# A change to a kernel

A Trainium2 kernel in raw Bass. Each change is traced through the code before it is run; then its result is given, and at the end why.

## The inputs

The reference program's inputs, by name, type and shape:

~~~text
x: float32 [16, 64, 128, 128]
L0_conv_weight: float32 [64, 64, 3, 3]
L1_conv_dictionary: float32 [1024, 512]
~~~

## The kernel

This version passes the check below. Parts that the changes do not touch are left out, as marked.

~~~python
import numpy as np
import concourse.bass as bass
from concourse import mybir
from contextlib import ExitStack
F32 = mybir.dt.float32
F16 = mybir.dt.float16
BF16 = mybir.dt.bfloat16
U32 = mybir.dt.uint32
ALU = mybir.AluOpType
ACT = mybir.ActivationFunctionType
AX = mybir.AxisListType
P = 128
CIN = 64
W = 128
PAIRS = 64
# ... lines 16 to 19 left out
ATOMS = 512
NA = ATOMS // P
KMAX = 5
T = 4
GROUPS = 2
TILES = T * GROUPS
# ... lines 26 to 31 stand in the diff
SLOTS = GROUPS * KMAX * T
GN_EPS = 1e-5
# ... lines 34 to 66 stand in the diff
    ctx = ExitStack()
    with ctx:
        def sb(name, shape, dt=F32):
            return ctx.enter_context(nc.sbuf_tensor(name, shape, dt))
        def sem(name):
            return ctx.enter_context(nc.semaphore(name))
        xa = [sb(f"xa{n}", [P, PAIRS + 2, W]) for n in range(2)]
        xn = sb("xn", [P, XN_RING, CP + 1, W + 2])
        z = sb("z", [P, 2, 2, PATCH, P])
        dn = sb("dn", [P, ND, ATOMS])
# ... lines 77 to 80 left out
        hot = sb("hot", [P, T, ATOMS], BF16)
        mask = sb("mask", [P, T, ATOMS], F16)
        ce = sb("ce", [P, KMAX, ATOMS])
        ct = sb("ct", [P, NA, T * P])
        junk = sb("junk", [P, 4, ATOMS], BF16)
        count = sb("count", [P, ATOMS], F16)
        ident = sb("ident", [P, P])
        avg = sb("avg", [P, P])
        top8 = sb("top8", [P, T, 8])
        idx8 = sb("idx8", [P, T, 8], U32)
        which = sb("which", [P, GROUPS, KMAX, T])
        hsel = sb("hsel", [P, GROUPS, KMAX, T])
        v = sb("v", [P, GROUPS, KMAX, KMAX, T])
        rd = sb("rd", [P, GROUPS, KMAX, T])
        nl = sb("nl", [P, GROUPS, KMAX, KMAX, T])
        na = sb("na", [P, GROUPS, KMAX, T])
        sq = sb("sq", [P, KMAX, T])
# ... lines 98 to 106 stand in the diff
        gen_ps = [ctx.enter_context(nc.psum_tensor(f"gen_ps{n}", [P, ATOMS], F32)) for n in range(2)]
        ct_ps = ctx.enter_context(nc.psum_tensor("ct_ps", [P, NA, P], F32))
        score = [ctx.enter_context(nc.psum_tensor(f"score{n}", [P, ATOMS], F32)) for n in range(2)]
        st_ps = ctx.enter_context(nc.psum_tensor("st_ps", [P, ATOMS], F32))
        setup(nc, ctx, sem, w_taps, atoms, ident_in, avg_in, gram, dn, dt_, wc, h, u, count, ident, avg,
              rd, gen_ps, ct_ps, st_ps)
        x_loaded = [sem(f"x_loaded{q}") for q in range(QUARTERS)]
        x_edge = [sem(f"x_edge{n}") for n in range(2)]
        vector_passed = sem("vector_passed")
# ... lines 116 to 122 stand in the diff
        xn_ready = sem("xn_ready")
        conv_done = sem("conv_done")
        x1_ready = sem("x1_ready")
        x1_stats = sem("x1_stats")
# ... lines 127 to 129 left out
        h_updated = sem("h_updated")
        h_masked = sem("h_masked")
        score_ready = sem("score_ready")
        top_found = sem("top_found")
# ... lines 134 to 142 stand in the diff
        ce_turned = sem("ce_turned")
        ct_ready = sem("ct_ready")
        recon_done = sem("recon_done")
# ... lines 146 to 163 stand in the diff
            if loop:
                return True, True, True
            return i < images, 1 <= i <= images, i >= 2
        block = ctx.enter_context(nc.Block())
        @block.sync
        def _(sp):
            for q in range(QUARTERS):
                loaded(sp, q, 0, 0)
            sp.wait_ge(x_edge[0], 16)
            for q in range(QUARTERS // 2):
                sp.wait_ge(x_loaded[q], 16)
                loaded(sp, q, 1, 1)
            def stop_until(sem_, value):
                sp.wait_ge(sem_, value)
                sp.sem_inc(sync_passed, 1)
            def period(i, par, loop=False):
                own, b, p = parts(i, loop)
# ... lines 181 to 187 stand in the diff
                        if p:
                            stop_until(out_stored[q], at(i, 16, -16))
                        elif i == 1:
                            stop_until(x_loaded[q], 16)
                            if q == QUARTERS - 1:
                                stop_until(x_edge[1], 16)
                        if not (isinstance(i, int) and i == 0):
                            loaded(sp, q, i, par)
# ... lines 196 to 202 stand in the diff
                            stop_until(out_stored[q], at(i, 16, 0))
                            loaded(sp, q, i + 1, 1 - par)
# ... lines 205 to 251 stand in the diff
                    act.wait_ge(gn_step, at(img, 2 * GN_STEPS, 2 * GN_STEPS))
                    if not (isinstance(img, int) and img == 0 and t < 2):
                        act.wait_ge(corr_done, at(img, TILES, t - 1))
                    for ph in range(2):
                        rows = xa[q][:, 1 + t * TP + ph:1 + (t + 1) * TP:2, :]
                        last = act.activation(z[:, t % 2, ph].rearrange("p j (h w) -> p h w j", h=TP // 2),
                                              rows.rearrange("p h (w j) -> p h w j", j=PATCH), ACT.Identity,
                                              scale=fac[q][:, 1, 0:1], bias=fac[q][:, 1, 1:2])
                    last.then_inc(z_ready, 1)
                elif kind == "h":
                    t, = a
                    img = i - 1 if t >= T else i
                    act.wait_ge(corr_done, at(img, TILES, t + 1))
                    if not (isinstance(img, int) and img == 0):
                        act.wait_ge(picked, at(img, GROUPS * PICKS, (t // T + 1) * PICKS - GROUPS * PICKS))
                    act.activation(h[:, t, :], gen_ps[t % 2][:], ACT.Copy).then_inc(h_ready, 1)
                elif kind == "xn":
                    c, = a
                    if c == 0:
                        act.wait_ge(gn_step, at(i, 2 * GN_STEPS, GN_STEPS))
                        for n in range(2):
                            act.wait_ge(x_edge[n], at(i, 16, 16))
                    if not (isinstance(i, int) and i == 0 and c < XN_RING):
                        act.wait_ge(conv_done, at(i, CHUNKS, c - XN_RING + 1))
                    for tau in range(2):
                        src = 1 - tau
                        ps_, pd = slice(64 * src, 64 * src + 64), slice(64 * tau, 64 * tau + 64)
                        rows = slice(c * CP + tau, c * CP + tau + CP + 1)
                        sc, bi = fac[par][ps_, 0, 0:1], fac[par][ps_, 0, 1:2]
                        act.activation(xn[pd, c % XN_RING, :, 1:W + 1], xa[par][ps_, rows, :], ACT.Identity,
                                       scale=sc, bias=bi)
                        for to, of in ((0, W - 1), (W + 1, 0)):
# ... lines 284 to 295 stand in the diff
                    if b:
                        if k > 0:
                            act.wait_ge(h_masked, at(img, LATER, (g * (KMAX - 1) + k - 1) * T + t + 1))
                        else:
                            act.wait_ge(h_ready, at(img, TILES, g * T + t + 1))
                        if not (isinstance(img, int) and img == 0 and s < 2):
# ... lines 302 to 354 stand in the diff
                        .rearrange("p h (w j) -> p j h w", j=PATCH)[:, pj]
# ... lines 356 to 378 stand in the diff
                else:
                    stop_until(gn_root, at(i, 2, n + 1))
                    dve.reciprocal(gsc[:, 5:6], gsc[:, 4:5]).then_inc(gn_step, 1)
                    after(6)
                    dve.tensor_tensor(gsc[:, 6:7], gsc[:, 3:4], gsc[:, 5:6], ALU.mult).then_inc(gn_step, 1)
                    after(7)
                    dve.tensor_scalar(gsc[:, 7:8], gsc[:, 6:7], gsc[:, 4:5], 0.5, ALU.add, ALU.mult)\
                        .then_inc(gn_step, 1)
                    after(8)
                    dve.reciprocal(fac[par][:, n, 0:1], gsc[:, 7:8]).then_inc(gn_step, 1)
                    after(9)
                    dve.tensor_scalar(fac[par][:, n, 1:2], gsc[:, 0:1], -1.0, fac[par][:, n, 0:1], ALU.mult, ALU.mult)\
                        .then_inc(gn_step, 1)
            def pursuit_step(img, g, k, between):
                base = (g * KMAX + k) * T
                later = (g * (KMAX - 1) + k - 1) * T
                picks = g * PICKS + T * sum(1 + j for j in range(k))
                def search(t):
                    n = base + t
                    stop_until(score_ready, at(img, SLOTS, n + 1))
                    dve.max(top8[:, t, :], score[n % 2][:]).then_inc(top_found, 1)
                def locate(t):
                    n = base + t
                    if k:
                        dve.wait_ge(row_loaded[t], at(img, 16 * GROUPS * (KMAX - 1), 16 * (g * (KMAX - 1) + k)))
                    stop_until(top_found, at(img, SLOTS, n + 1))
# ... lines 405 to 419 stand in the diff
                            out=junk[:, n % 4, :], in0=h[:, g * T + t, :] if j < 0 else u[:, t, j, :],
                            in1=hot[:, t, :], scale=1.0, scalar=0.0, op0=ALU.mult, op1=ALU.add,
# ... lines 422 to 430 stand in the diff
                        one_hot(t - 1)
                    locate(t)
                    if t > 0:
                        between(base + t - 1)
                        pick(t - 1)
                one_hot(T - 1)
# ... lines 437 to 483 stand in the diff
                done = g * ALG + (1 if k == 0 else 6 * k)
                dve.wait_ge(alg_step, at(img, GROUPS * ALG, done))
                for j in range(k):
                    for t in range(T):
                        if j == 0:
                            dve.wait_ge(row_loaded[t], at(img, 16 * GROUPS * (KMAX - 1), 16 * (g * (KMAX - 1) + k + 1)))
                        else:
                            dve.wait_ge(row_step, at(img, GROUPS * ROWS, rows + (j - 1) * T + t + 1))
                        dve.scalar_tensor_tensor(u[:, t, k, :], u[:, t, j, :], nl[:, g, k, j, t:t + 1], u[:, t, k, :],
                                                 ALU.mult, ALU.add).then_inc(row_step, 1)
                for t in range(T):
                    if k == 0:
                        dve.wait_ge(row_loaded[t], at(img, 16 * GROUPS * (KMAX - 1), 16 * (g * (KMAX - 1) + 1)))
                    else:
                        dve.wait_ge(row_step, at(img, GROUPS * ROWS, rows + (k - 1) * T + t + 1))
                    hh = h[:, g * T + t, :]
# ... lines 500 to 510 stand in the diff
                            for t in range(T):
# ... lines 512 to 525 stand in the diff
            def turn(img, g):
                for t in range(T):
                    n = g * T + t
                    for j in range(KMAX):
                        pe.wait_ge(ce_ready, at(img, TILES * KMAX, n * KMAX + j + 1))
                        if j == 0 and not (isinstance(img, int) and img == 0 and n == 0):
                            pe.wait_ge(ct_ready, at(img, TILES, n))
                        for a in range(NA):
                            last = pe.matmul(ct_ps[:, a, :], ce[:, j, a * P:(a + 1) * P], ident[:], is_transpose=True,
                                             start=(j == 0 and a == 0), stop=(j == KMAX - 1), skip_group_check=True)
                        last.then_inc(ce_turned, 1)
            def recon(img, g):
                for d in range(ND):
                    if d == 0:
                        pe.wait_ge(ct_ready, at(img, TILES, (g + 1) * T))
                    if d < 2:
                        after = img + 1 if g else img
                        pe.wait_ge(h_ready, at(after, TILES, (T if g else TILES) - 1 + d)
                                   if not (isinstance(after, int) and after >= images) else at(images - 1, TILES, TILES))
                    else:
                        pe.wait_ge(recon_added, at(img, GROUPS * ND, g * ND + d - 1))
# ... lines 547 to 549 left out
            def correlate(img, half):
                for t in range(half * T, half * T + T):
                    pe.wait_ge(z_ready, at(img, TILES, t + 1))
                    if t % T >= 2:
                        pe.wait_ge(h_ready, at(img, TILES, t - 1))
                    elif not (isinstance(img, int) and img == 0):
                        pe.wait_ge(recon_added, at(img, GROUPS * ND, (1 + half) * ND - GROUPS * ND - 1 + t % T))
                    elif half:
                        pe.wait_ge(h_ready, t - 1)
                    for d in range(ND):
                        last = pe.matmul(gen_ps[t % 2][:], z[:, t % 2, d // PATCH, d % PATCH, :], dn[:, d, :],
                                         start=(d == 0), stop=(d == ND - 1))
# ... lines 562 to 568 stand in the diff
                for c in range(CHUNKS):
                    pe.wait_ge(xn_ready, at(i, CHUNKS, c + 1))
                    if not (isinstance(i, int) and i == 0 and c < 2):
                        pe.wait_ge(x1_ready, at(i, CHUNKS, c - 1))
                    for m in range(2 * TAPS):
                        rows, tap = divmod(m, TAPS)
                        last = pe.matmul(conv_ps[c % 2][:], wc[:, m, :], xn[:, c % XN_RING, rows:rows + CP, tap:tap + W],
                                         start=(m == 0), stop=(m == 2 * TAPS - 1))
                    last.then_inc(conv_done, 1)
# ... lines 578 to 583 stand in the diff
                if own:
                    average(i, 0)
                    convolve(i)
                if b:
                    turn(i - 1, 0)
                if own:
                    average(i, 1)
                if b:
# ... lines 592 to 599 stand in the diff
    atoms_in = sem("atoms_in")
# ... lines 601 to 615 left out
    with nc.Block() as block:
        @block.sync
        def _(sp):
            sp.dma_start(dn[:], atoms).then_inc(atoms_in, 16)
            sp.dma_start(ident[:], ident_in).then_inc(consts_in, 16)
            sp.dma_start(avg[:], avg_in).then_inc(consts_in, 16)
            sp.wait_ge(cleared, 1)
# ... lines 623 to 629 left out
            sp.wait_ge(taps_in, 16 * 6)
            for a in range(NA):
                sp.wait_ge(gram_copied, 2 * a + 2)
                sp.dma_start(gram[a * P:(a + 1) * P, :], u[:, a, 0, :]).then_inc(gram_out, 16)
            sp.wait_ge(gram_out, 16 * NA)
        @block.gpsimd
        def _(pool):
# ... lines 637 to 640 left out
        def _(act):
            act.wait_ge(atoms_in, 16)
            for d in range(ND):
                act.activation(u[:, d // 2, d % 2, :], dn[:, d, :], ACT.Square).then_inc(squared, 1)
            act.wait_ge(summed, 1)
            act.activation(h[:, 0, :], st_ps[:], ACT.Sqrt).then_inc(rooted, 1)
            for n in range(2 * NA):
                act.wait_ge(turned, n + 1)
                a, half = divmod(n, 2)
                act.activation(dt_[:, a, half * 4:half * 4 + 4, :], ct_ps[:], ACT.Copy).then_inc(turned_copied, 1)
        @block.vector
        def _(dve):
# ... lines 653 to 658 left out
            dve.reciprocal(h[:, 2, :], h[:, 1, :]).then_inc(inverse, 1)
# ... lines 660 to 678 left out
        def _(pe):
# ... lines 680 to 721 left out
~~~

## The check

Each version is built for the chip and then run in the instruction-level simulator with its race detector on. The run must end, and the outputs must be finite and agree with the reference within bounds. A version can fail by a data race, a semaphore race, a deadlock, NaN or inf, wrong values, a read of memory that it has not written, or a refusal by the build. The simulator fills memory that was never written with NaN and refuses most reads of bytes that still belong to an earlier tile. The race detector takes semaphore waits and drains, with what follows from them, as order. Queue order serves between TensorE's matmuls and transposes, except in the row-tile case below; on another engine it does not order a compute instruction's write after an earlier compute instruction's read, whatever the distance. It also counts as data races, when nothing orders them, two engines on one PSUM bank and 32-partition quadrant, reads included; two matmuls from different row tiles of one tiling mode into one bank and quadrant; and two Pool instructions in which different Q7 cores both read or both write the same 16 partitions, the cores being counted from each operand's start partition. A wait on an engine's compute instruction covers its earlier compute instructions. Most reads of SBUF or PSUM bytes last written under another tensor's name are refused, padding included.

## Change 1, to the kernel above

~~~diff
--- before.py
+++ after.py
@@ -26,6 +26,8 @@
 TP = PAIRS // TILES
 CP = 4
 CHUNKS = PAIRS // CP
+SWEEP = 8
+SUMS = 2 * (PAIRS // SWEEP) + 2
 QUARTERS = 4
 QP = PAIRS // QUARTERS
 XN_RING = 4
@@ -34,33 +36,57 @@
 NORM_EPS = 1e-10
 DIAG_EPS = 1e-5
 GN_STEPS = 10
-PICKS = T * sum(1 + k for k in range(KMAX))
+PICKS = T * (sum(1 + k for k in range(KMAX - 1)) + 1)
 ROWS = T * sum(range(KMAX - 1))
-ALG = 1 + 6 * (KMAX - 1) - 1 + 1 + 2 * (KMAX - 1)
+ALG = 1 + 6 * (KMAX - 2) - 1
+SOLVE = 6 + 1 + 2 * (KMAX - 1)
 VECTOR_PLAN = {
-    1: [("ra", 1, 0), ("xs", 0)], 2: [("xs", 1), ("ra", 1, 1)], 3: [("ra", 1, 2), ("ra", 1, 3)],
-    4: [("ra", 1, 4), ("ra", 1, 5)], 5: [("ra", 1, 6)], 6: [("ra", 1, 7)],
-    9: [("xs", 2)], 10: [("xs", 3), ("gn", 0, 0)], 11: [("gn", 0, 1), ("gn", 0, 2)],
-    13: [("ca", 0), ("ca", 1)], 14: [("ca", 2), ("ca", 3)], 15: [("ca", 4)], 16: [("ca", 5), ("ca", 6)],
-    17: [("ca", 7), ("ca", 8)], 18: [("ca", 9)], 19: [("ca", 10)], 21: [("ca", 11)],
-    22: [("ca", 12)], 23: [("ca", 13)], 24: [("ca", 14)],
-    25: [("ca", 15), ("ce", 0, 0), ("zs",), ("gn", 1, 0)], 26: [("ce", 0, 1), ("ce", 0, 2)],
+    0: [("co", 1), ("ce", 1, 0), ("ce", 1, 1)], 1: [("ce", 1, 2)],
+    2: [("ce", 1, 3), ("ra", 1, 0), ("ra", 1, 1)], 3: [("ra", 1, 2)], 4: [("ra", 1, 3), ("ra", 1, 4)],
+    5: [("ra", 1, 5), ("ra", 1, 6)], 6: [("ra", 1, 7)], 11: [("gn", 0, 1), ("gn", 0, 2)],
+    13: [("ca", 0), ("ca", 1)], 14: [("ca", 2), ("ca", 3), ("zs", 0), ("zs", 1)], 15: [("ca", 4), ("zs", 2)],
+    16: [("ca", 5), ("ca", 6), ("zs", 3), ("zs", 4)], 17: [("ca", 7), ("ca", 8), ("zs", 5), ("zs", 6)],
+    18: [("ca", 9), ("zs", 7), ("zs", 8)], 19: [("ca", 10), ("zs", 9)], 21: [("ca", 11), ("zs", 10), ("co", 0)],
+    22: [("ca", 12), ("zs", 11)], 23: [("ca", 13), ("zs", 12)], 24: [("ca", 14), ("zs", 13)],
+    25: [("ca", 15), ("zs", 14), ("ce", 0, 0), ("zs", 15), ("gn", 1, 0)], 26: [("ce", 0, 1), ("ce", 0, 2)],
     27: [("ce", 0, 3), ("gn", 1, 1)], 28: [("gn", 1, 2)], 29: [("ra", 0, 0)], 30: [("ra", 0, 1), ("ra", 0, 2)],
     31: [("ra", 0, 3)], 32: [("ra", 0, 4), ("ra", 0, 5)], 33: [("ra", 0, 6)], 34: [("ra", 0, 7)],
 }
+POOL_PLAN = {
+    0: [("vp", 1, 3)], 16: [("vp", 0, 0)], 17: [("vp", 0, 1)], 18: [("vp", 0, 2)], 19: [("vp", 0, 3)],
+    37: [("vp", 1, 0)], 38: [("vp", 1, 1)], 39: [("vp", 1, 2)],
+}
 SCALAR_PLAN = {
-    0: [("ct", 1, 2)], 1: [("ct", 1, 3)],
-    3: [("z", 4)], 4: [("z", 5)], 7: [("h", 4), ("z", 6)], 8: [("h", 5), ("z", 7)], 9: [("h", 6)], 10: [("h", 7)],
-    11: [("rt", 0)], 12: [("xn", 0), ("xn", 1), ("xn", 2)], 13: [("xn", 3), ("xn", 4)], 14: [("xn", 5), ("xn", 6)],
-    15: [("xn", 7)], 16: [("xn", 8), ("xn", 9)], 17: [("xn", 10)], 18: [("xn", 11), ("xn", 12)],
-    20: [("xn", 13)], 22: [("xn", 14)], 23: [("xn", 15)],
-    26: [("ct", 0, 0)], 27: [("ct", 0, 1), ("ct", 0, 2)], 28: [("ct", 0, 3), ("rt", 1)],
-    30: [("z", 0)], 31: [("z", 1)], 35: [("h", 0), ("z", 2)], 36: [("h", 1), ("z", 3)],
-    37: [("h", 2)], 38: [("h", 3)],
+    0: [("vs", 1, 2), ("vs", 1, 3)], 1: [("sm", 0), ("ct", 1, 0)], 2: [("ct", 1, 1), ("ct", 1, 2)],
+    3: [("ct", 1, 3), ("z", 4)], 4: [("z", 5), ("sm", 1)], 7: [("h", 4), ("z", 6)],
+    8: [("h", 5), ("z", 7), ("sm", 2)], 9: [("h", 6), ("sm", 3), ("me",), ("sv", 0)],
+    10: [("h", 7), ("sv", 1), ("sv", 2), ("sv", 3), ("va",)], 11: [("rt", 0)],
+    12: [("xn", 0), ("xn", 1), ("xn", 2)], 13: [("xn", 3), ("xn", 4)], 14: [("xn", 5), ("xn", 6)],
+    15: [("xn", 7)], 16: [("xn", 8), ("xn", 9)], 17: [("vs", 0, 0), ("xn", 10)],
+    18: [("vs", 0, 1), ("xn", 11), ("xn", 12)], 19: [("vs", 0, 2)], 20: [("xn", 13), ("vs", 0, 3)],
+    22: [("xn", 14)], 23: [("xn", 15)], 26: [("ct", 0, 0)], 27: [("ct", 0, 1), ("ct", 0, 2)],
+    28: [("ct", 0, 3), ("rt", 1)], 30: [("z", 0)], 31: [("z", 1)], 35: [("h", 0), ("z", 2)],
+    36: [("h", 1), ("z", 3)], 37: [("h", 2)], 38: [("h", 3), ("vs", 1, 0)], 39: [("vs", 1, 1)],
 }
-OWN = ("xs", "ca", "zs", "gn", "xn", "rt")
+OWN = ("sm", "me", "sv", "va", "ca", "zs", "gn", "xn", "rt")
+def lag(what, s):
+    kind, n = what[0], what[-1]
+    if kind in OWN or (kind in "zh" and n < T):
+        return 0
+    return 2 if kind not in "zh" and what[1] == 1 and s < SLOTS // 2 else 1
+class Image:
+    def __init__(self, turn, n):
+        self.turn, self.n = turn, n
+    def __sub__(self, less):
+        return Image(self.turn, self.n - less)
+    def __add__(self, more):
+        return Image(self.turn, self.n + more)
+def number(image):
+    return image if isinstance(image, int) else image.turn * 2 + image.n
 def at(image, per_image, n):
-    return image * per_image + n
+    if isinstance(image, int):
+        return image * per_image + n
+    return image.turn * (2 * per_image) + (image.n * per_image + n)
 def preact_conv_pursuit(nc, x, w_taps, atoms, ident_in, avg_in, out):
     images = x.shape[0]
     gram = nc.dram_tensor("gram_rows", (ATOMS, ATOMS), F32).ap()
@@ -98,9 +124,15 @@
         ss = sb("ss", [P, T])
         dd = sb("dd", [P, T])
         xc = sb("xc", [P, GROUPS, KMAX, T])
+        sq_last = sb("sq_last", [P, KMAX - 1, T])
+        ss_last = sb("ss_last", [P, T])
+        dd_last = sb("dd_last", [P, T])
         tmp = sb("tmp", [P, KMAX, T])
-        bn = [sb(f"bn{n}", [P, CHUNKS, 6]) for n in range(2)]
-        mv = sb("mv", [P, 2])
+        bn = sb("bn", [P, CHUNKS, 6])
+        mv = sb("mv", [P, 2, 2])
+        minus_mean = sb("minus_mean", [P, 1])
+        sums = sb("sums", [P, 2, PAIRS // SWEEP])
+        junk_sums = sb("junk_sums", [P, SWEEP, W], BF16)
         gsc = sb("gsc", [P, 8])
         fac = [sb(f"fac{n}", [P, 2, 2]) for n in range(2)]
         conv_ps = [ctx.enter_context(nc.psum_tensor(f"conv_ps{n}", [P, CP, W], F32)) for n in range(2)]
@@ -116,7 +148,7 @@
         pool_passed = sem("pool_passed")
         sync_passed = sem("sync_passed")
         out_stored = [sem(f"out_stored{q}") for q in range(QUARTERS)]
-        x_stats = sem("x_stats")
+        x_sums = sem("x_sums")
         gn_step = sem("gn_step")
         gn_sum = sem("gn_sum")
         gn_root = sem("gn_root")
@@ -134,9 +166,13 @@
         atom_found = sem("atom_found")
         which_ready = sem("which_ready")
         hot_ready = sem("hot_ready")
+        mask_started = sem("mask_started")
         mask_ready = sem("mask_ready")
         picked = sem("picked")
         alg_step = sem("alg_step")
+        v_product = sem("v_product")
+        v_summed = sem("v_summed")
+        solve_step = sem("solve_step")
         row_step = sem("row_step")
         row_loaded = [sem(f"row_loaded{t}") for t in range(T)]
         ce_ready = sem("ce_ready")
@@ -146,18 +182,18 @@
         recon_added = sem("recon_added")
         LATER = SLOTS - GROUPS * T
         def loaded(eng, q, image, par):
-            eng.dma_start(xa[par][:, 1 + q * QP:1 + (q + 1) * QP, :], x[image][:, q * QP:(q + 1) * QP, :])\
+            eng.dma_start(xa[par][:, 1 + q * QP:1 + (q + 1) * QP, :], x[number(image)][:, q * QP:(q + 1) * QP, :])\
                 .then_inc(x_loaded[q], 16)
             if q == 0:
-                eng.dma_start(xa[par][:, PAIRS + 1, :], x[image][:, 0, :]).then_inc(x_edge[0], 16)
+                eng.dma_start(xa[par][:, PAIRS + 1, :], x[number(image)][:, 0, :]).then_inc(x_edge[0], 16)
             if q == QUARTERS - 1:
-                eng.dma_start(xa[par][:, 0, :], x[image][:, PAIRS - 1, :]).then_inc(x_edge[1], 16)
+                eng.dma_start(xa[par][:, 0, :], x[number(image)][:, PAIRS - 1, :]).then_inc(x_edge[1], 16)
         def periods(eng, period):
             period(0, 0)
             period(1, 1)
             with eng.Fori(0, (images - 2) // 2) as j:
-                period(j * 2 + 2, 0, True)
-                period(j * 2 + 3, 1, True)
+                period(Image(j, 2), 0, True)
+                period(Image(j, 3), 1, True)
             period(images, 0)
             period(images + 1, 1)
         def parts(i, loop):
@@ -181,7 +217,7 @@
                 if p:
                     stop_until(recon_added, at(i, 2 * ND, -2 * ND))
                     for q in (2, 3):
-                        sp.dma_start(out[i - 2][:, q * QP:(q + 1) * QP, :], xa[par][:, 1 + q * QP:1 + (q + 1) * QP, :])\
+                        sp.dma_start(out[number(i - 2)][:, q * QP:(q + 1) * QP, :], xa[par][:, 1 + q * QP:1 + (q + 1) * QP, :])\
                             .then_inc(out_stored[q], 16)
                 if own:
                     for q in (2, 3):
@@ -196,7 +232,7 @@
                 if b:
                     stop_until(recon_added, at(i, 2 * ND, -ND))
                     for q in (0, 1):
-                        sp.dma_start(out[i - 1][:, q * QP:(q + 1) * QP, :],
+                        sp.dma_start(out[number(i - 1)][:, q * QP:(q + 1) * QP, :],
                                      xa[1 - par][:, 1 + q * QP:1 + (q + 1) * QP, :]).then_inc(out_stored[q], 16)
                     if loop or i + 1 < images:
                         for q in (0, 1):
@@ -205,47 +241,72 @@
             period(0, 0)
             period(1, 1)
             with sp.Fori(0, (images - 4) // 2) as j:
-                period(j * 2 + 2, 0, True)
-                period(j * 2 + 3, 1, True)
+                period(Image(j, 2), 0, True)
+                period(Image(j, 3), 1, True)
             for i in range(images - 2, images + 2):
                 period(i, i % 2)
             for q in range(QUARTERS):
                 sp.wait_ge(out_stored[q], 16 * images)
         @block.gpsimd
         def _(pool):
+            def stop_until(sem_, value):
+                pool.wait_ge(sem_, value)
+                pool.sem_inc(pool_passed, 1)
+            def extra(what, i, par, back):
+                kind, *a = what
+                if kind == "vp":
+                    g, t = a
+                    pool.wait_ge(hot_ready, at(i - back, SLOTS, (g * KMAX + KMAX - 1) * T + t + 1))
+                    for j in range(KMAX - 1):
+                        pool.tensor_tensor(u[:, t, j, :], u[:, t, j, :], hot[:, t, :], ALU.mult).then_inc(v_product, 1)
             def period(i, par, loop=False):
-                _, b, _ = parts(i, loop)
-                if not b:
-                    return
+                here = own, b, p = parts(i, loop)
                 img = i - 1
                 for g in range(GROUPS):
                     for k in range(KMAX):
+                        for t in range(T if b and k > 0 else 0):
+                            n = (g * (KMAX - 1) + k - 1) * T + t
+                            pool.wait_ge(h_updated, at(img, LATER, n + 1))
+                            if k > 1:
+                                pool.wait_ge(mask_ready, at(img, TILES * (KMAX - 2),
+                                                            (g * (KMAX - 2) + k - 2) * T + t + 1))
+                            pool.tensor_tensor(h[:, g * T + t, :], h[:, g * T + t, :], mask[:, t, :], ALU.mult)\
+                                .then_inc(h_masked, 1)
                         for t in range(T):
-                            if k > 0:
-                                n = (g * (KMAX - 1) + k - 1) * T + t
-                                pool.wait_ge(h_updated, at(img, LATER, n + 1))
-                                pool.tensor_tensor(h[:, g * T + t, :], h[:, g * T + t, :], mask[:, t, :], ALU.mult)\
-                                    .then_inc(h_masked, 1)
-                        for t in range(T if k < KMAX - 1 else 0):
                             n = (g * KMAX + k) * T + t
-                            pool.wait_ge(atom_found, at(img, SLOTS, n + 1))
-                            pool.sem_inc(pool_passed, 1)
-                            pool.indirect_dma_start(u[:, t, k, :], None, gram,
-                                                    bass.IndirectOffsetOnAxis(ap=idx8[:, t, 0:1], axis=0))\
-                                .then_inc(row_loaded[t], 16)
+                            if b and k < KMAX - 1:
+                                stop_until(atom_found, at(img, SLOTS, n + 1))
+                                if k == 0 and not (isinstance(img, int) and img == 0 and g == 0):
+                                    stop_until(v_summed, at(img, TILES * (KMAX - 1), (g * T + t + 1 - T) * (KMAX - 1)))
+                                pool.indirect_dma_start(u[:, t, k, :], None, gram,
+                                                        bass.IndirectOffsetOnAxis(ap=idx8[:, t, 0:1], axis=0))\
+                                    .then_inc(row_loaded[t], 16)
+                            if b and 0 < k < KMAX - 1:
+                                pool.wait_ge(hot_ready, at(img, SLOTS, n + 1))
+                                pool.tensor_tensor(mask[:, t, :], mask[:, t, :], hot[:, t, :], ALU.subtract)\
+                                    .then_inc(mask_ready, 1)
+                            for what in POOL_PLAN.get(n, ()):
+                                if here[lag(what, n)]:
+                                    extra(what, i, par, lag(what, n))
             periods(pool, period)
         @block.scalar
         def _(act):
-            def extra(what, i, par):
+            def extra(what, i, par, back):
                 kind, *a = what
                 if kind == "ct":
                     g, t = a
-                    img = i - 2 if g and t >= 2 else i - 1
+                    img = i - back
                     n = g * T + t
                     act.wait_ge(ce_turned, at(img, TILES * KMAX, (n + 1) * KMAX))
                     if not (isinstance(img, int) and img == 0 and g == 0):
                         act.wait_ge(recon_done, at(img, GROUPS * ND, g * ND))
                     act.activation(ct[:, :, t * P:(t + 1) * P], ct_ps[:], ACT.Copy).then_inc(ct_ready, 1)
+                elif kind == "vs":
+                    g, t = a
+                    for j in range(KMAX - 1):
+                        act.wait_ge(v_product, at(i - back, TILES * (KMAX - 1), (g * T + t) * (KMAX - 1) + j + 1))
+                        act.activation(u[:, t, j, :], u[:, t, j, :], ACT.Copy,
+                                       accum_out=v[:, g, KMAX - 1, j, t:t + 1]).then_inc(v_summed, 1)
                 elif kind == "z":
                     t, = a
                     img, q = (i - 1, 1 - par) if t >= T else (i, par)
@@ -284,12 +345,35 @@
                             last = act.activation(xn[pd, c % XN_RING, :, to:to + 1],
                                                   xa[par][ps_, rows, of:of + 1], ACT.Identity, scale=sc, bias=bi)
                     last.then_inc(xn_ready, 1)
+                elif kind in ("sm", "sv"):
+                    q, = a
+                    sweep = kind == "sv"
+                    act.wait_ge(x_loaded[q], at(i, 16, 16))
+                    for n in range(q * QP // SWEEP, (q + 1) * QP // SWEEP):
+                        m = sweep * (PAIRS // SWEEP + 2) + n
+                        if m or not isinstance(i, int) or i:
+                            act.wait_ge(x_sums, at(i, SUMS, m))
+                        act.activation(junk_sums[:], xa[par][:, 1 + n * SWEEP:1 + (n + 1) * SWEEP, :],
+                                       ACT.Square if sweep else ACT.Identity,
+                                       bias=minus_mean[:, 0:1] if sweep else 0.0,
+                                       accum_out=sums[:, sweep, n:n + 1]).then_inc(x_sums, 1)
+                elif kind == "me":
+                    n = PAIRS // SWEEP
+                    for dst, scale in ((minus_mean[:, 0:1], -1.0 / (PAIRS * W)), (mv[:, 0, 0:1], 1.0 / (PAIRS * W))):
+                        act.wait_ge(x_sums, at(i, SUMS, n))
+                        act.activation(junk_sums[:, 0, 0:PAIRS // SWEEP], sums[:, 0, :], ACT.Identity, scale=scale,
+                                       accum_out=dst).then_inc(x_sums, 1)
+                        n += 1
+                elif kind == "va":
+                    act.wait_ge(x_sums, at(i, SUMS, SUMS))
+                    act.activation(junk_sums[:, 0, 0:PAIRS // SWEEP], sums[:, 1, :], ACT.Identity, scale=1.0 / (PAIRS * W),
+                                   accum_out=mv[:, 0, 1:2]).then_inc(gn_step, 1)
                 elif kind == "rt":
                     n, = a
                     act.wait_ge(gn_step, at(i, 2 * GN_STEPS, n * GN_STEPS + 5))
                     act.activation(gsc[:, 4:5], gsc[:, 3:4], ACT.Sqrt).then_inc(gn_root, 1)
             def period(i, par, loop=False):
-                own, b, p = parts(i, loop)
+                here = own, b, p = parts(i, loop)
                 img = i - 1
                 for s in range(SLOTS):
                     g, k, t = s // (KMAX * T), s // T % KMAX, s % T
@@ -302,53 +386,25 @@
                             act.wait_ge(atom_found, at(img, SLOTS, s - 1))
                         act.activation(score[s % 2][:], h[:, g * T + t, :], ACT.Abs).then_inc(score_ready, 1)
                     for what in SCALAR_PLAN.get(s, ()):
-                        first = what[0] in OWN or (what[0] in "zh" and what[1] < T)
-                        second = what[0] in "zh" and what[1] >= T or what[0] == "ct" and what[1] == 0
-                        if own if first else b if second else p:
-                            extra(what, i, par)
-                if b:
-                    for t in (0, 1):
-                        extra(("ct", 1, t), i, par)
+                        if here[lag(what, s)]:
+                            extra(what, i, par, lag(what, s))
             periods(act, period)
         @block.vector
         def _(dve):
             def stop_until(sem_, value):
                 dve.wait_ge(sem_, value)
                 dve.sem_inc(vector_passed, 1)
-            def extra(what, i, par):
+            def extra(what, i, par, back):
                 kind, *a = what
-                if kind == "xs":
-                    q, = a
-                    dve.wait_ge(x_loaded[q], at(i, 16, 16))
-                    for c in range(q * CHUNKS // QUARTERS, (q + 1) * CHUNKS // QUARTERS):
-                        dve.bn_stats(bn[0][:, c, :], xa[par][:, 1 + c * CP:1 + (c + 1) * CP, :]).then_inc(x_stats, 1)
-                elif kind == "ca":
+                if kind == "ca":
                     c, = a
                     dve.wait_ge(conv_done, at(i, CHUNKS, c + 1))
                     dve.wait_ge(xn_ready, at(i, CHUNKS, min(c + 2, CHUNKS)))
                     dst = xa[par][:, 1 + c * CP:1 + (c + 1) * CP, :]
                     dve.tensor_tensor(dst, conv_ps[c % 2][:], dst, ALU.add).then_inc(x1_ready, 1)
-                    if c > 0:
-                        x1_stat(i, par, c - 1)
-                elif kind == "zs":
-                    x1_stat(i, par, CHUNKS - 1)
-                elif kind == "gn":
-                    gn_part(i, par, *a)
-                elif kind == "ce":
-                    g, t = a
-                    img = i - 1
-                    n = g * T + t
-                    for j in range(KMAX):
-                        if t == 0 and j == 0:
-                            dve.wait_ge(which_ready, at(img, GROUPS * KMAX, (g + 1) * KMAX))
-                            dve.wait_ge(alg_step, at(img, GROUPS * ALG, (g + 1) * ALG))
-                        if not (isinstance(img, int) and img == 0 and n == 0):
-                            dve.wait_ge(ce_turned, at(img, TILES * KMAX, (n - 1) * KMAX + j + 1))
-                        dve.tensor_scalar(ce[:, j, :], count[:], which[:, g, j, t:t + 1], xc[:, g, j, t:t + 1],
-                                          ALU.is_equal, ALU.mult).then_inc(ce_ready, 1)
                 elif kind == "ra":
                     g, d = a
-                    img, q = (i - 2, par) if g else (i - 1, 1 - par)
+                    img, q = i - back, par if back == 2 else 1 - par
                     ph, pj = divmod(d, PATCH)
                     half = PAIRS // GROUPS
                     dst = xa[q][:, 1 + g * half + ph:1 + (g + 1) * half:2, :]\
@@ -356,23 +412,41 @@
                     dve.wait_ge(recon_done, at(img, GROUPS * ND, g * ND + d + 1))
                     dve.tensor_tensor(dst, gen_ps[d % 2][:].rearrange("p (h w) -> p h w", h=half // 2), dst, ALU.add)\
                         .then_inc(recon_added, 1)
+                elif kind == "zs":
+                    x1_stat(i, par, *a)
+                elif kind == "gn":
+                    gn_part(i, par, *a)
+                elif kind == "co":
+                    coefficients(i - back, *a)
+                elif kind == "ce":
+                    g, t = a
+                    img = i - back
+                    n = g * T + t
+                    for j in range(KMAX):
+                        if t == 0 and j == 0:
+                            dve.wait_ge(which_ready, at(img, GROUPS * KMAX, (g + 1) * KMAX))
+                            dve.wait_ge(solve_step, at(img, GROUPS * SOLVE, (g + 1) * SOLVE))
+                        if not (isinstance(img, int) and img == 0 and n == 0):
+                            dve.wait_ge(ce_turned, at(img, TILES * KMAX, (n - 1) * KMAX + j + 1))
+                        dve.tensor_scalar(ce[:, j, :], count[:], which[:, g, j, t:t + 1], xc[:, g, j, t:t + 1],
+                                          ALU.is_equal, ALU.mult).then_inc(ce_ready, 1)
             def x1_stat(i, par, c):
                 stop_until(x1_ready, at(i, CHUNKS, c + 1))
-                dve.bn_stats(bn[1][:, c, :], xa[par][:, 1 + c * CP:1 + (c + 1) * CP, :]).then_inc(x1_stats, 1)
+                dve.bn_stats(bn[:, c, :], xa[par][:, 1 + c * CP:1 + (c + 1) * CP, :]).then_inc(x1_stats, 1)
             def gn_part(i, par, n, part):
                 base = n * GN_STEPS
                 def after(step):
                     dve.wait_ge(gn_step, at(i, 2 * GN_STEPS, base + step))
                 if part == 0:
-                    stop_until(x1_stats if n else x_stats, at(i, CHUNKS, CHUNKS))
-                    dve.bn_aggr(mv[:], bn[n][:].rearrange("p c s -> p (c s)")).then_inc(gn_step, 1)
+                    stop_until(x1_stats, at(i, CHUNKS, CHUNKS))
+                    dve.bn_aggr(mv[:, 1, :], bn[:].rearrange("p c s -> p (c s)")).then_inc(gn_step, 1)
                 elif part == 1:
                     dve.wait_ge(gn_sum, at(i, 4, 2 * n + 1))
                     dve.tensor_copy(gsc[:, 0:1], st_ps[:, 0:1]).then_inc(gn_step, 1)
                     after(2)
-                    dve.tensor_tensor(gsc[:, 1:2], mv[:, 0:1], gsc[:, 0:1], ALU.subtract).then_inc(gn_step, 1)
+                    dve.tensor_tensor(gsc[:, 1:2], mv[:, n, 0:1], gsc[:, 0:1], ALU.subtract).then_inc(gn_step, 1)
                     after(3)
-                    dve.scalar_tensor_tensor(gsc[:, 2:3], gsc[:, 1:2], gsc[:, 1:2], mv[:, 1:2], ALU.mult, ALU.add)\
+                    dve.scalar_tensor_tensor(gsc[:, 2:3], gsc[:, 1:2], gsc[:, 1:2], mv[:, n, 1:2], ALU.mult, ALU.add)\
                         .then_inc(gn_step, 1)
                     dve.wait_ge(gn_sum, at(i, 4, 2 * n + 2))
                     dve.tensor_scalar(gsc[:, 3:4], st_ps[:, 1:2], GN_EPS, None, ALU.add).then_inc(gn_step, 1)
@@ -405,15 +479,18 @@
                     dve.max_index(idx8[:, t, :], top8[:, t, :], score[n % 2][:]).then_inc(atom_found, 1)
                 def one_hot(t):
                     dve.wait_ge(atom_found, at(img, SLOTS, base + t + 1))
+                    if k == 0 and not (isinstance(img, int) and img == 0 and g == 0):
+                        dve.wait_ge(v_product, at(img, TILES * (KMAX - 1), (g * T + t + 1 - T) * (KMAX - 1)))
                     dve.tensor_scalar(hot[:, t, :], count[:], idx8[:, t, 0:1], None, ALU.is_equal)\
                         .then_inc(hot_ready, 1)
                     if k == 0:
                         dve.tensor_scalar(mask[:, t, :], count[:], idx8[:, t, 0:1], None, ALU.not_equal)\
-                            .then_inc(mask_ready, 1)
+                            .then_inc(mask_started, 1)
                 def pick(t):
-                    n = picks + t * (k + 1)
+                    count_here = k + 1 if k < KMAX - 1 else 1
+                    n = picks + t * count_here
                     dve.wait_ge(hot_ready, at(img, SLOTS, base + t + 1))
-                    for j in range(-1, k):
+                    for j in range(-1, count_here - 1):
                         if not (isinstance(img, int) and img == 0 and n < 4):
                             dve.wait_ge(picked, at(img, GROUPS * PICKS, n - 3))
                         dve.tensor_tensor_reduce(
@@ -422,9 +499,6 @@
                             accum_out=hsel[:, g, k, t:t + 1] if j < 0 else v[:, g, k, j, t:t + 1])\
                             .then_inc(picked, 1)
                         n += 1
-                    if 0 < k < KMAX - 1:
-                        dve.tensor_tensor(mask[:, t, :], mask[:, t, :], hot[:, t, :], ALU.subtract)\
-                            .then_inc(mask_ready, 1)
                 for t in range(T):
                     search(t)
                     if t > 0:
@@ -437,47 +511,54 @@
                 dve.tensor_copy(which[:, g, k, :], idx8[:, :, 0]).then_inc(which_ready, 1)
                 between(base + T - 1)
                 pick(T - 1)
+            def factor_row(g, k, wait, step, n, squares, total, pivot):
+                wait(n)
+                dve.scalar_tensor_tensor(nl[:, g, k, 0:k, :], v[:, g, k, 0:k, :], -1.0, rd[:, g, 0:k, :],
+                                         ALU.mult, ALU.mult).then_inc(step, 1)
+                wait(n + 1)
+                dst = squares[:, 0:k, :] if k > 1 else total[:].rearrange("p (a t) -> p a t", a=1)
+                dve.tensor_tensor(dst, nl[:, g, k, 0:k, :], v[:, g, k, 0:k, :], ALU.mult).then_inc(step, 1)
+                n += 2
+                wait(n)
+                if k > 1:
+                    dve.tensor_reduce(total[:], squares[:, 0:k, :].rearrange("p j t -> p t j"), axis=AX.X, op=ALU.add)\
+                        .then_inc(step, 1)
+                    n += 1
+                    wait(n)
+                dve.tensor_scalar(pivot[:], total[:], 1.0, DIAG_EPS, ALU.add, ALU.max).then_inc(step, 1)
+                wait(n + 1)
+                dve.reciprocal(rd[:, g, k, :], pivot[:]).then_inc(step, 1)
+                wait(n + 2)
+                dve.scalar_tensor_tensor(na[:, g, k, :], hsel[:, g, k, :], -1.0, rd[:, g, k, :], ALU.mult, ALU.mult)\
+                    .then_inc(step, 1)
             def algebra(img, g, k):
-                n = g * ALG + (1 + 6 * (k - 1) - 1 if k > 1 else k)
-                def after(step):
-                    dve.wait_ge(alg_step, at(img, GROUPS * ALG, step))
                 dve.wait_ge(picked, at(img, GROUPS * PICKS, g * PICKS + T * sum(1 + j for j in range(k + 1))))
                 if k == 0:
                     dve.tensor_scalar(na[:, g, 0, :], hsel[:, g, 0, :], -1.0, None, ALU.mult).then_inc(alg_step, 1)
                     return
-                after(n)
-                dve.scalar_tensor_tensor(nl[:, g, k, 0:k, :], v[:, g, k, 0:k, :], -1.0, rd[:, g, 0:k, :],
-                                         ALU.mult, ALU.mult).then_inc(alg_step, 1)
-                after(n + 1)
-                dst = sq[:, 0:k, :] if k > 1 else ss[:].rearrange("p (a t) -> p a t", a=1)
-                dve.tensor_tensor(dst, nl[:, g, k, 0:k, :], v[:, g, k, 0:k, :], ALU.mult).then_inc(alg_step, 1)
-                n += 2
-                after(n)
-                if k > 1:
-                    dve.tensor_reduce(ss[:], sq[:, 0:k, :].rearrange("p j t -> p t j"), axis=AX.X, op=ALU.add)\
-                        .then_inc(alg_step, 1)
-                    n += 1
-                    after(n)
-                dve.tensor_scalar(dd[:], ss[:], 1.0, DIAG_EPS, ALU.add, ALU.max).then_inc(alg_step, 1)
-                after(n + 1)
-                dve.reciprocal(rd[:, g, k, :], dd[:]).then_inc(alg_step, 1)
-                after(n + 2)
-                dve.scalar_tensor_tensor(na[:, g, k, :], hsel[:, g, k, :], -1.0, rd[:, g, k, :], ALU.mult, ALU.mult)\
-                    .then_inc(alg_step, 1)
+                def wait(n):
+                    dve.wait_ge(alg_step, at(img, GROUPS * ALG, n))
+                factor_row(g, k, wait, alg_step, g * ALG + (1 + 6 * (k - 1) - 1 if k > 1 else 1), sq, ss, dd)
             def coefficients(img, g):
-                n = (g + 1) * ALG - 1 - 2 * (KMAX - 1)
-                def after(step):
-                    dve.wait_ge(alg_step, at(img, GROUPS * ALG, step))
-                after(n)
-                dve.tensor_scalar(xc[:, g], na[:, g], -1.0, None, ALU.mult).then_inc(alg_step, 1)
+                n = g * SOLVE
+                def wait(n):
+                    dve.wait_ge(solve_step, at(img, GROUPS * SOLVE, n))
+                dve.wait_ge(alg_step, at(img, GROUPS * ALG, (g + 1) * ALG))
+                dve.wait_ge(picked, at(img, GROUPS * PICKS, (g + 1) * PICKS))
+                stop_until(v_summed, at(img, TILES * (KMAX - 1), (g + 1) * T * (KMAX - 1)))
+                factor_row(g, KMAX - 1, wait if g else lambda n: wait(n) if n else None, solve_step, n,
+                           sq_last, ss_last, dd_last)
+                n += 6
+                wait(n)
+                dve.tensor_scalar(xc[:, g], na[:, g], -1.0, None, ALU.mult).then_inc(solve_step, 1)
                 n += 1
                 for k in range(KMAX - 1, 0, -1):
-                    after(n)
+                    wait(n)
                     dve.tensor_tensor(tmp[:, 0:k, :], nl[:, g, k, 0:k, :],
-                                      xc[:, g, k:k + 1, :].to_broadcast([P, k, T]), ALU.mult).then_inc(alg_step, 1)
-                    after(n + 1)
+                                      xc[:, g, k:k + 1, :].to_broadcast([P, k, T]), ALU.mult).then_inc(solve_step, 1)
+                    wait(n + 1)
                     dve.tensor_tensor(xc[:, g, 0:k, :], xc[:, g, 0:k, :], tmp[:, 0:k, :], ALU.add)\
-                        .then_inc(alg_step, 1)
+                        .then_inc(solve_step, 1)
                     n += 2
             def project(img, g, k):
                 rows = g * ROWS + T * sum(range(k))
@@ -500,11 +581,11 @@
                     dve.scalar_tensor_tensor(hh, u[:, t, k, :], na[:, g, k, t:t + 1], hh, ALU.mult, ALU.add)\
                         .then_inc(h_updated, 1)
             def period(i, par, loop=False):
-                own, b, p = parts(i, loop)
+                here = own, b, p = parts(i, loop)
                 def between(s):
                     for what in VECTOR_PLAN.get(s, ()):
-                        if own if what[0] in OWN else b if what[1] == 0 else p:
-                            extra(what, i, par)
+                        if here[lag(what, s)]:
+                            extra(what, i, par, lag(what, s))
                 for g in range(GROUPS):
                     for k in range(KMAX):
                         if not b:
@@ -512,14 +593,9 @@
                                 between((g * KMAX + k) * T + t)
                             continue
                         pursuit_step(i - 1, g, k, between)
-                        algebra(i - 1, g, k)
                         if k < KMAX - 1:
+                            algebra(i - 1, g, k)
                             project(i - 1, g, k)
-                    if b:
-                        coefficients(i - 1, g)
-                if b:
-                    for t in range(T):
-                        extra(("ce", 1, t), i, par)
             periods(dve, period)
         @block.tensor
         def _(pe):
@@ -562,7 +638,7 @@
                     last.then_inc(corr_done, 1)
             def average(i, n):
                 pe.wait_ge(gn_step, at(i, 2 * GN_STEPS, n * GN_STEPS + 1))
-                pe.matmul(st_ps[:, 0:1], avg[:], mv[:, 0:1], start=True, stop=True).then_inc(gn_sum, 1)
+                pe.matmul(st_ps[:, 0:1], avg[:], mv[:, n, 0:1], start=True, stop=True).then_inc(gn_sum, 1)
                 pe.wait_ge(gn_step, at(i, 2 * GN_STEPS, n * GN_STEPS + 4))
                 pe.matmul(st_ps[:, 1:2], avg[:], gsc[:, 2:3], start=True, stop=True).then_inc(gn_sum, 1)
             def convolve(i):
@@ -578,6 +654,7 @@
             def period(i, par, loop=False):
                 own, b, p = parts(i, loop)
                 if p:
+                    turn(i - 2, 1)
                     recon(i - 2, 1)
                 if b:
                     correlate(i - 1, 1)
@@ -592,8 +669,6 @@
                     recon(i - 1, 0)
                 if own:
                     correlate(i, 0)
-                if b:
-                    turn(i - 1, 1)
             periods(pe, period)
 def setup(nc, ctx, sem, w_taps, atoms, ident_in, avg_in, gram, dn, dt_, wc, h, u, count, ident, avg,
           rd, gen_ps, ct_ps, st_ps):
~~~

### Trace

1. Hunks in order.
 - Constants: `SWEEP`, `SUMS` = 2·8+2 = 18, `PICKS` = 4·(10+1) = 44, `ALG` = 18, `SOLVE` = 15.
 - Plans: `VECTOR_PLAN` and `SCALAR_PLAN` rewritten, `POOL_PLAN` new. Helpers `lag`, `Image`, `number`, `at`.
 - Buffers: `sq_last`, `ss_last`, `dd_last`, `minus_mean`, `sums`, `junk_sums`; `bn` single, `mv` [P,2,2].
 - Semaphores: `x_sums`, `mask_started`, `v_product`, `v_summed`, `solve_step`.
 - Sync: image numbers become `Image`.
 - Pool: takes the mask subtract and the products `vp`.
 - ACT: takes `vs`, `sm`, `me`, `sv`, `va`; `ct` of group 1 moves one period on.
 - DVE: `xs` goes, `zs` covers all chunks, last factor row moves to `coefficients`.
 - PE: `turn(.,1)` moves to the next period's start; `average` reads `mv[:, n]`.

2. Indices. `at(Image(j,2),per,n)` = j·2per+2per+n, equal to (2j+2)·per+n. `lag` gives `("co",1)` at slot 0 two periods, `("vp",1,0)` at 37 one, `("ct",1,3)` at 3 two, `("z",4)` one. In period images+1 only lag 2 runs: `co 1`, `ce 1`, `ra 1`, `ct 1`, `vp 1 3`, `vs 1 2/3`. Every tile is served exactly once.

3. Counts. Picks for k=4 start at 40 with one each, ending at 44. Algebra: k=0 gives 1, k=1 adds 5 (6), k=2 gives 12, k=3 gives 18; `done` = 6k matches. `factor_row` at k=4 adds 6, then 1, then 8: 15. Mask subtracts for k=1..3 make 12 per group, 24 per image, matching `TILES * (KMAX - 2)`. The multiply at k=2 waits for (3g)·4+t+1, the k=1 subtract.

4. Does Pool overwrite `mask` while its own multiply still reads it? The subtract waits `hot_ready` of slot n; `hot` follows the search, that follows the ACT score, and that waits `h_masked` of this tile. Ordered. At k=1 nothing waits `mask_started`, but `h_updated` is a later DVE instruction and covers it. DVE's new mask at k=0 of the next group follows the k=4 scores, hence the k=4 multiplies.

5. Is `hot[:, t]` rewritten under a reader? Pool's k=1..3 reads precede `mask_ready`, which the next multiply waits. The k=4 product reader is met by `dve.wait_ge(v_product, ... (g*T+t+1-T)*(KMAX-1))`: for g=1,t=0 that is 4; for g=0,t=3 it is the previous image's full 32. DVE's own `pick` readers precede a `locate` whose completion `one_hot` awaits through `atom_found`.

6. `u`. Pool's in-place product waits the k=4 `hot_ready`, after DVE's last projection and its row waits. ACT waits each `v_product` and writes in place, accumulating into `v[:, g, 4, j, t]`. The next row load at k=0 waits `v_summed`: (t+1)·4 in group 1, 16+4(t+1) of the prior image in group 0. Rows 1..3 load later. `coefficients` waits 16 or 32 before reading `v`. The Copy and the multiply have SBUF operands, legal on both engines.

7. Deadlock around slot 0. ACT: score 0, then `vs 1 2`, `vs 1 3`, then score 1. `vs 1 3` needs Pool's `vp 1 3` after Pool slot 0, which needs `atom_found` of slot 0 and `vs 1 0` (ACT slot 38). DVE `locate(0)` needs only score 0. It moves. Pool slots 2 and 3 need these sums; available. DVE then does search 1, `one_hot(0)`, `locate(1)`, `co 1`, `ce 1 0`, `ce 1 1`. The latter waits the PE transpose of tile 4, which needs no new ct.

8. `ct 1 0` at ACT slot 1 follows score 1 and needs `ce 1 0` in between(0), issued after search 1: satisfied. `ct 1 2` at slot 2 needs `ce 1 2` in between(1), after search 2: satisfied. `ct 1 3` at slot 3 needs between(2), after search 3. `ra 1 0` in between(2) needs `ct 1 3`, which needs only score 3. PE's `turn(i-2,1)` precedes `recon(i-2,1)`.

9. Middle slots. `vs 0 0` at 17 needs hot 16, issued after search 17; score 17 precedes. `vs 0 3` at 20 needs hot 19, at a step's end. Could `vs` starve `ca`? between(17) has `ca 8` wanting `xn_ready` 10, chunk 9, ACT slot 16. between(18) has `ca 9` wanting 11, chunk 10, ACT slot 17. `xn 12` wants `conv_done` 9, which needs `ca 6` in between(16). No cycle. `rt 0` at 11 needs `gn 0 1` in between(11), run before search 12. End slots: `vs 1 0` at 38 needs hot 36, `vs 1 1` at 39 needs hot 37; both follow scores already sent.

10. New statistics. `sm` has m=0..7, `me` waits 8 and 9, `sv` has m=10..17, `va` waits 18. Each waits its predecessor, so `minus_mean` is complete before Square. `sums` columns are all written first. Scale 1/8192 matches 64·128 elements; accumulation is fp32 while the junk is bf16. The Trainium skill's ScalarE tables page says the accumulator adds fp32 results.

11. `gn_step` now has two producers. Could `va` of image i increment before DVE's last step of image i-1? ACT's z tiles wait 20 of image i-1 in the previous period, so it is ordered, as is reuse of `st_ps`, `mv` and `junk_sums` after `va`. The same wait orders PE's next `average` after DVE's reads of that bank.

12. `xa`. `sm` reads quarters after `x_loaded`; quarters 2,3 load after `ra 1 7` (slot 6), `sm 2` is at slot 8. `ca` writes after `xn_ready` and `conv_done`, later than all sweeps on ACT. `zs(c)` always follows `ca c` and waits `x1_ready`; `zs` 0..15 are all planned, giving 16.

13. h writes. `h 4` waits all picks of the previous image, `h 0` the group-0 picks; with `PICKS` 44 both include the k=4 read. `coefficients` for g=0 skips wait(0), but its earlier readers lie before many DVE self-waits, among them `locate`.

14. Space. Growth is junk_sums 2048, sums 64, others about 100, less one bn of 384: near 1.8 KiB. The shapes of `u`, `h`, `wc`, `dt_` are in left-out lines, so no total can be formed.

15. Forecast: no fault appears. The riskiest access is Pool's and ACT's in-place use of `u` against the next row load, closed by `stop_until(v_summed, ...)`, with `hot` closed by the `v_product` wait. Remaining doubt lies in a missed slot cycle and in space.

Verdict before the run: it passes the check (chance of passing: 83 in 100).

### Result

The version passed the check.

## Why change 1 passed

A near version failed with a data race:

~~~text
RaceCondition: Single-core race (core 0)
READ(sums) without proper synchronization with prior op WRITE(sums) which is Activation instruction #35, but this READ is only synchronized with Activation instructions through #34.
Prior Instruction I-2344 : ACT Activation wait:S[x_sums]>=17 out=[dt.bfloat16@junk_sums_set:[[1024, 128], [1, 1024]], dt.float32@sums_set+15:[[16, 128], [1, 1]]] in=[dt.float32@xa0_set+7296:[[8448, 128], [1, 1024]], dt.float32@minus_mean_set:[[1, 128], [1, 1]], 1, 0] func=ActivationFunctionType.Square  update:S[x_sums]++1
[cut]
~~~

From that version to this one (the hunks that bear on the fault; one other is left out):

~~~diff
--- before.py
+++ after.py
@@ -27,6 +27,6 @@
 CP = 4
 CHUNKS = PAIRS // CP
-SP = 8
-SUMS = 2 * (PAIRS // SP) + 2
+SWEEP = 8
+SUMS = 2 * (PAIRS // SWEEP) + 2
 QUARTERS = 4
 QP = PAIRS // QUARTERS
@@ -59,8 +59,9 @@
 SCALAR_PLAN = {
     0: [("vs", 1, 2), ("vs", 1, 3)], 1: [("sm", 0), ("ct", 1, 0)], 2: [("ct", 1, 1), ("ct", 1, 2)],
-    3: [("ct", 1, 3), ("z", 4)], 4: [("z", 5), ("sm", 1)], 5: [("sm", 2)], 6: [("sm", 3), ("me",), ("sv", 0)],
-    7: [("h", 4), ("z", 6), ("sv", 1)], 8: [("h", 5), ("z", 7), ("sv", 2)], 9: [("h", 6), ("sv", 3), ("va",)],
-    10: [("h", 7)], 11: [("rt", 0)], 12: [("xn", 0), ("xn", 1), ("xn", 2)], 13: [("xn", 3), ("xn", 4)],
-    14: [("xn", 5), ("xn", 6)], 15: [("xn", 7)], 16: [("xn", 8), ("xn", 9)], 17: [("vs", 0, 0), ("xn", 10)],
+    3: [("ct", 1, 3), ("z", 4)], 4: [("z", 5), ("sm", 1)], 7: [("h", 4), ("z", 6)],
+    8: [("h", 5), ("z", 7), ("sm", 2)], 9: [("h", 6), ("sm", 3), ("me",), ("sv", 0)],
+    10: [("h", 7), ("sv", 1), ("sv", 2), ("sv", 3), ("va",)], 11: [("rt", 0)],
+    12: [("xn", 0), ("xn", 1), ("xn", 2)], 13: [("xn", 3), ("xn", 4)], 14: [("xn", 5), ("xn", 6)],
+    15: [("xn", 7)], 16: [("xn", 8), ("xn", 9)], 17: [("vs", 0, 0), ("xn", 10)],
     18: [("vs", 0, 1), ("xn", 11), ("xn", 12)], 19: [("vs", 0, 2)], 20: [("xn", 13), ("vs", 0, 3)],
     22: [("xn", 14)], 23: [("xn", 15)], 26: [("ct", 0, 0)], 27: [("ct", 0, 1), ("ct", 0, 2)],
@@ -349,22 +350,22 @@
                     sweep = kind == "sv"
                     act.wait_ge(x_loaded[q], at(i, 16, 16))
-                    for n in range(q * QP // SP, (q + 1) * QP // SP):
-                        m = sweep * (PAIRS // SP + 2) + n
+                    for n in range(q * QP // SWEEP, (q + 1) * QP // SWEEP):
+                        m = sweep * (PAIRS // SWEEP + 2) + n
                         if m or not isinstance(i, int) or i:
                             act.wait_ge(x_sums, at(i, SUMS, m))
-                        act.activation(junk_sums[:], xa[par][:, 1 + n * SP:1 + (n + 1) * SP, :],
+                        act.activation(junk_sums[:], xa[par][:, 1 + n * SWEEP:1 + (n + 1) * SWEEP, :],
                                        ACT.Square if sweep else ACT.Identity,
                                        bias=minus_mean[:, 0:1] if sweep else 0.0,
                                        accum_out=sums[:, sweep, n:n + 1]).then_inc(x_sums, 1)
                 elif kind == "me":
-                    n = PAIRS // SP
+                    n = PAIRS // SWEEP
                     for dst, scale in ((minus_mean[:, 0:1], -1.0 / (PAIRS * W)), (mv[:, 0, 0:1], 1.0 / (PAIRS * W))):
                         act.wait_ge(x_sums, at(i, SUMS, n))
-                        act.activation(junk_sums[:, 0, 0:PAIRS // SP], sums[:, 0, :], ACT.Identity, scale=scale,
+                        act.activation(junk_sums[:, 0, 0:PAIRS // SWEEP], sums[:, 0, :], ACT.Identity, scale=scale,
                                        accum_out=dst).then_inc(x_sums, 1)
                         n += 1
                 elif kind == "va":
-                    act.wait_ge(x_sums, at(i, SUMS, SUMS - 1))
-                    act.activation(junk_sums[:, 0, 0:PAIRS // SP], sums[:, 1, :], ACT.Identity, scale=1.0 / (PAIRS * W),
+                    act.wait_ge(x_sums, at(i, SUMS, SUMS))
+                    act.activation(junk_sums[:, 0, 0:PAIRS // SWEEP], sums[:, 1, :], ACT.Identity, scale=1.0 / (PAIRS * W),
                                    accum_out=mv[:, 0, 1:2]).then_inc(gn_step, 1)
                 elif kind == "rt":
~~~

The easiest place to break is the end of the new statistics chain on ScalarE. Per image, `x_sums` rises by 8 in `sm`, 2 in `me` and 8 in `sv`: 18, equal to `SUMS`. `va` reads all of `sums[:, 1, :]`, so it must wait for the last sweep itself. `act.wait_ge(x_sums, at(i, SUMS, SUMS))` does that.

The near version waited `SUMS - 1`, 17. Its message names the Square that waits `x_sums` at 17 and writes `sums_set+15`, column 7 of the second row. A count of 17 covers only the sweep before it, hence "only synchronized with Activation instructions through #34". The message as shown does not name the reader, but in the code only `va` reads the second row of `sums`; `me` reads the first. The deciding rule comes from the message: issue order on ScalarE does not order a read after a write. The Trainium skill's VectorE page agrees, reporting a ScalarE accumulator output read stale by the next op.

The plan lines differ too. With `("sm", 2)` at slot 5, ACT would wait for a load that needs `("ra", 1, 7)` of slot 6, which runs after search 7, while score 7 is still behind ACT. A deadlock there is likely, but the near version's run reported the race and does not show it. This version puts `("sm", 2)` at slot 8.

Elsewhere `v_summed` guards the reload of `u`, and `v_product` guards `hot`.

On a chip. No chip run of this version is shown, and a pass in the simulator leaves that open.

The trace in hindsight. The forecast was right. Step 10 decided it: the counts 0..7, 8 and 9, 10..17 and 18 are those of the code. Step 12 rightly set `sm 2` at slot 8 against `ra 1 7` at slot 6.

Step 1 is false in "`ct` of group 1 moves one period on": only t = 0 and 1 move, as t = 2 and 3 already ran with `img = i - 2`. Step 8 is false in "needs only score 3": `ct 1 3` waits `ce_turned` at 40 for its image, so it also needs `ce 1 3` of between(2).

Step 14 left the space total open because of left-out lines. The pass settles that doubt, and that of a missed slot cycle, for the simulated run.

To carry over. When statistics move to a chain of ScalarE accumulations that share one counting semaphore, recount the increments and check that the final reader waits for the last writer's own increment. Check also that each wait placed in an engine's slot plan can be met without work queued behind it on that engine.
